# A change to a kernel

A Trainium2 kernel in raw Bass. Each change is traced through the code before it is run; then its result is given, and at the end why.

## The inputs

From the reference program:

~~~python
kernel_name = 'mk_seq_preln_d1_jaxref_r4_332231'
_drawn_inputs = setup_inputs
def setup_inputs(seed: int=0):
    np.random.seed(seed)
    _w = jnp.asarray
    def _L0_attn_setup():
        import jax, jax.numpy as jnp
        import numpy as np
        B, S, QD = (2, 1024, 512)
        H, D = (32, 64)
        INNER = H * D
        key = jax.random.key(seed)
        ks = jax.random.split(key, 6)
        scale = 1.0 / np.sqrt(QD)
        return {'hidden_states': jax.random.normal(ks[0], (B, S, QD), dtype=jnp.float32), 'Wq': jax.random.normal(ks[1], (QD, INNER), dtype=jnp.float32) * scale, 'Wk': jax.random.normal(ks[2], (QD, INNER), dtype=jnp.float32) * scale, 'Wv': jax.random.normal(ks[3], (QD, INNER), dtype=jnp.float32) * scale, 'Wo': jax.random.normal(ks[4], (INNER, QD), dtype=jnp.float32) * (1.0 / np.sqrt(INNER)), 'bo': jax.random.normal(ks[5], (QD,), dtype=jnp.float32) * 0.01}
    _L0_attn_in = _L0_attn_setup()
    def _L0_ffn_setup():
        import jax, jax.numpy as jnp
        import numpy as np
        E, TOP_K, D, H = (8, 2, 512, 352)
        B, S = (2, 512)
        key = jax.random.key(seed)
        ks = jax.random.split(key, 8)
        x = jax.random.normal(ks[0], (B, S, D), dtype=jnp.float32)
        gate_w = jax.random.normal(ks[1], (E, D), dtype=jnp.float32) * (1.0 / np.sqrt(D))
        gate_b = jax.random.normal(ks[2], (E,), dtype=jnp.float32) * 0.01
        bias = jnp.zeros((E,), dtype=jnp.float32)
        w1 = jax.random.normal(ks[3], (E, H, D), dtype=jnp.float32) * (1.0 / np.sqrt(D))
        b1 = jax.random.normal(ks[4], (E, H), dtype=jnp.float32) * 0.01
        w2 = jax.random.normal(ks[5], (E, D, H), dtype=jnp.float32) * (1.0 / np.sqrt(H))
        b2 = jax.random.normal(ks[6], (E, D), dtype=jnp.float32) * 0.01
        return {'x': x, 'gate_w': gate_w, 'gate_b': gate_b, 'bias': bias, 'w1': w1, 'b1': b1, 'w2': w2, 'b2': b2}
    _L0_ffn_in = _L0_ffn_setup()
    _d = {'L0_attn_hidden_states': _L0_attn_in['hidden_states'], 'L0_attn_Wq': _L0_attn_in['Wq'], 'L0_attn_Wk': _L0_attn_in['Wk'], 'L0_attn_Wv': _L0_attn_in['Wv'], 'L0_attn_Wo': _L0_attn_in['Wo'], 'L0_attn_bo': _L0_attn_in['bo'], 'L0_ffn_gate_w': _L0_ffn_in['gate_w'], 'L0_ffn_gate_b': _L0_ffn_in['gate_b'], 'L0_ffn_bias': _L0_ffn_in['bias'], 'L0_ffn_w1': _L0_ffn_in['w1'], 'L0_ffn_b1': _L0_ffn_in['b1'], 'L0_ffn_w2': _L0_ffn_in['w2'], 'L0_ffn_b2': _L0_ffn_in['b2']}
    _x0 = _d['L0_attn_hidden_states']
    _d['L0_attn_hidden_states'] = jax.random.normal(jax.random.fold_in(jax.random.key(seed), 1), (1, 2048, 512), dtype=_x0.dtype)
    del _x0
    return _d
def setup_inputs(seed=0):
    import zlib
    import numpy as np
    out = dict(_drawn_inputs(seed))
    spreads = {'L0_ffn_bias': (0.0, 0.1)}
    factors = {'L0_ffn_b1': 8.0, 'L0_ffn_b2': 8.0}
    for name, (base, spread) in spreads.items():
        noise = np.random.default_rng([zlib.crc32(name.encode()), seed]).standard_normal(out[name].shape)
        drawn = base * np.exp(spread * noise) if base else spread * noise
        out[name] = jnp.asarray(drawn.astype(out[name].dtype))
    for name, factor in factors.items():
        out[name] = (out[name] * factor).astype(out[name].dtype)
    return out
~~~

## The kernel

This version passes the check below. Parts that the changes do not touch are left out, as marked.

~~~python
from contextlib import ExitStack
import concourse.bass as bass
from concourse import mybir
F32 = mybir.dt.float32
F32R = mybir.dt.float32r
BF16 = mybir.dt.bfloat16
F16 = mybir.dt.float16
I32 = mybir.dt.int32
U16 = mybir.dt.uint16
U32 = mybir.dt.uint32
ALU = mybir.AluOpType
ACT = mybir.ActivationFunctionType
# ... lines 13 to 28 left out
EH = E * H
HB = 3
HR = H - 2 * P
W1T = EH // P
# ... lines 33 to 42 left out
def block_kernel(nc, x, Wq, Wk, Wv, Wo, bo, gate_w, gate_b, gbias, w1, b1, w2, b2, out):
# ... lines 44 to 123 left out
    b1T = sb("b1T", HB * E, M0 + 7552)
# ... lines 125 to 129 left out
    w2_hi = sb("w2_hi", E * HB * D, 88 * KB, F32R)
    w2_lo = sb("w2_lo", E * HB * D, 136 * KB, F32R)
    w1_at = [(n * KB) for n in (152, 154, 156, 158, 190, 192, *range(104, 122, 2), 134, 136, 194, 182, 184, 186, 188)]
    w1_in = [sb(f"w1_in{k}", D, w1_at[k]) for k in range(W1T)]
# ... lines 134 to 154 left out
    before = small_sb("before", P, BF16)
# ... lines 156 to 180 left out
    hT_hi = [sb("hT_hi0", HB * P, 186 * KB + 1408, F32R), sb("hT_hi1", HB * P, M0 + 5120, F32R)]
# ... lines 182 to 185 left out
    hT_lo = [sb("hT_lo0", HB * P, 195 * KB, F32R), sb("hT_lo1", HB * P, 195 * KB + 1536, F32R)]
# ... lines 187 to 190 left out
    with ExitStack() as ctx:
# ... lines 192 to 252 left out
        m_put = sem("m_put")
        m_hi_ready = sem("m_hi_ready")
        m_lo_ready = sem("m_lo_ready")
        wq_hi_ready = sem("wq_hi_ready")
        wq_lo_ready = sem("wq_lo_ready")
        s_xnTin = sem("s_xnTin")
        q_put = sem("q_put")
        q_ready = sem("q_ready")
        qs_ready = sem("qs_ready")
        qsT_put = sem("qsT_put")
        qsT_hi_ready = sem("qsT_hi_ready")
        qsT_lo_ready = sem("qsT_lo_ready")
        o_put = sem("o_put")
        s_xin = sem("s_xin")
        xb_ready = sem("xb_ready")
        x2_ready = sem("x2_ready")
        x2_stored = sem("x2_stored")
        xn2_ready = sem("xn2_ready")
        xp_ready = sem("xp_ready")
        s_xr = sem("s_xr")
        xr_zeroed = sem("xr_zeroed")
        zero_early = sem("zero_early")
        s_xr_last = sem("s_xr_last")
        dots_done = sem("dots_done")
        xn2T_put = sem("xn2T_put")
        xn2T_ready = sem("xn2T_ready")
        score_put = sem("score_put")
        score_ready = sem("score_ready")
        dump_stored = sem("dump_stored")
        zero_ready = sem("zero_ready")
        r_consts = sem("r_consts")
        top_done = sem("top_done")
        topi_done = sem("topi_done")
        top_kept = sem("top_kept")
        s_w1a = sem("s_w1a")
        s_w1b = sem("s_w1b")
        s_w1c = sem("s_w1c")
        s_w2 = [sem(f"s_w2{e}") for e in range(E)]
        b2_put = sem("b2_put")
        w_put = sem("w_put")
        w_hi_ready = sem("w_hi_ready")
        w_lo_ready = sem("w_lo_ready")
        neg_ready = sem("neg_ready")
        w_sub_put = sem("w_sub_put")
        w_act_ready = sem("w_act_ready")
        meta_filled = sem("meta_filled")
        s_meta = [sem(f"s_meta{i}") for i in range(2)]
        s_metain = sem("s_metain")
        meta_src_ready = sem("meta_src_ready")
        route_step = sem("route_step")
        mask_ready = sem("mask_ready")
        cum_ready = sem("cum_ready")
        rank_put = sem("rank_put")
        slot_ready = sem("slot_ready")
        table_step = sem("table_step")
        tiles_step = sem("tiles_step")
        up_to_ready = sem("up_to_ready")
        experts_ready = sem("experts_ready")
        after_ready = sem("after_ready")
        meta_put = sem("meta_put")
        ids_ready = sem("ids_ready")
        far_ready = sem("far_ready")
        tanh_ready = sem("tanh_ready")
        gates_ready = sem("gates_ready")
        hT_ones = sem("hT_ones")
        s_xt = [sem(f"s_xt{b}") for b in range(2)]
        rows_ready = sem("rows_ready")
        rec_lo = sem("rec_lo")
        rec_hi = sem("rec_hi")
        s_add = [sem(f"s_add{i}") for i in range(2)]
        gT_hi_ready = sem("gT_hi_ready")
        gT_lo_ready = sem("gT_lo_ready")
        h_put = sem("h_put")
        h_ready = sem("h_ready")
        hT_put = sem("hT_put")
        hT_ready = sem("hT_ready")
        hT_hi_ready = sem("hT_hi_ready")
        hT_lo_ready = sem("hT_lo_ready")
        y_put = sem("y_put")
        y_ready = sem("y_ready")
# ... lines 333 to 339 stand in the diff
            if k < W1T:
                return bank.rearrange("p (f n) -> p f n", f=FB), P, \
                    w1_to[:, :].rearrange("p (f n) -> p f n", f=FB)[:, :, k * P:(k + 1) * P]
            e, hb = divmod(k - W1T, HB)
            w = min(P, W2C - hb * P)
            at_ = (e * HB + hb) * D
            return bank[0:w], w, w2_to[0:w, at_:at_ + D]
        WK_SPLIT = ((2, 1), (3, 1), (4, 1), (5, 1), (8, 2), (9, 2), (10, 2), (11, 2), (13, 3), (14, 3), (15, 3), (15, 3))
        wk_blocks = lambda n: [(c, i % FB) for i, (m, c) in enumerate(WK_SPLIT) if m == n]
        WQ_SPLIT = ((2, 1), (2, 3), (3, 1), (3, 2))
        FIRST = ((0, 0), (0, 1), (1, 0), (1, 1), (0, 2), (1, 2), (0, 3), (1, 3))
        block = ctx.enter_context(nc.Block(no_gpsimd_drain=True))
        f = lambda a: a.bitcast(F32)
        wide = lambda a, n: a.unsqueeze(2).to_broadcast([P, a.shape[1], n])
        many = lambda a, n: a.unsqueeze(1).to_broadcast([P, n, a.shape[1]])
        by8 = lambda a: a.rearrange("p (n e) -> p n e", e=E)
        tiles_of, up_to, spare, past = (small[:, i * E:(i + 1) * E] for i in range(4))
        blocks = lambda a: a[:, :].rearrange("p (f n) -> p f n", f=FB)
        gw_bank = (pA[:, 0:512], pA[:, 512:1024], gw_late[:, 2 * D:3 * D])
        m_bank = lambda n: pA[:, 0:512] if isinstance(n, int) and n >= NP - 4 else pX[:, :]
        halves = lambda a: a[:, :].rearrange("p (a n) -> p a n", a=2)
        h_bank = lambda i, b: pA[:, 1024:1024 + H] if isinstance(i, int) and i == 0 else (pK[:, 0:H], pA[:, 0:H])[b]
        planes_of = lambda i, b: second if isinstance(i, int) and i in (1, 3) else xgT[b]
        hi_of = lambda i: gT_hi1 if isinstance(i, int) and i == 1 else gT_hi
        meta_bank = pA[:, 1536:1536 + 2 * TW]
        y_bank = (pK[:, 512:1024], pA[:, 512:1024])
        hT = pT[:, 0:HB * P]
        planes = lambda a: a[:, :].rearrange("p (h n) -> p h n", h=2)
        words = lambda a: a.bitcast(U16).rearrange("p (n h) -> p h n", h=2)
        @block.sync
        def _(sp):
            def load_wk(c):
                sp.dma_start(wk_in[:, :].rearrange("p (f n) -> p f n", f=FB),
                             Wk[:, c * CW:(c + 1) * CW].rearrange("(f p) n -> p f n", p=P)).then_inc(s_wk, 16)
            for g in range(4):
                for t in range(4 * g, 4 * g + 4):
                    sp.dma_start(xn[:, t * D:(t + 1) * D], x[t * P:(t + 1) * P, :]).then_inc(s_x[g] if t > 1 else (s_first, s_second)[t], 16)
                    if t == 0:
                        for b in range(FB):
                            sp.dma_start(wk_in[:, b * CW:(b + 1) * CW], Wk[b * P:(b + 1) * P, 0:CW]).then_inc(s_wk0[b], 16)
                if g == 0:
                    sp.dma_start(b1_in[:, :], b1).then_inc(s_b, 16)
                    sp.dma_start(b2_in[:, :], b2.rearrange("e (f n) -> (e f) n", n=P)).then_inc(s_b, 16)
                    sp.dma_start(gw_in[:, :], gate_w).then_inc(s_b, 16)
            sp.dma_start(bo_b[:, :], bo.partition_broadcast(P)).then_inc(s_small, 16)
            sp.dma_start(gb_b[:, :], gate_b.partition_broadcast(P)).then_inc(s_small, 16)
            sp.dma_start(gb2_b[:, :], gbias.partition_broadcast(P)).then_inc(s_small, 16)
            for c in range(1, NC):
                sp.wait_ge(wk_lo_ready, c * FB)
                load_wk(c)
            def load_wq(c):
                sp.dma_start(wk_in[:, :].rearrange("p (f n) -> p f n", f=FB),
                             Wq[:, c * CW:(c + 1) * CW].rearrange("(f p) n -> p f n", p=P)).then_inc(s_wq[c], 16)
            def load_pair(n, b):
                sp.dma_start(wv_in[:, b * D:(b + 1) * D].rearrange("p (f n) -> p f n", f=FB),
                             Wv[:, ds(n * P, P)].rearrange("(f p) n -> p f n", p=P)).then_inc(s_wv[b], 16)
                sp.dma_start(wo_in[:, b * D:(b + 1) * D], Wo[ds(n * P, P), :]).then_inc(s_wv[b], 16)
            load_pair(0, 0)
            load_pair(1, 1)
            sp.wait_ge(wk_lo_ready, NC * FB)
            load_wq(0)
            sp.wait_ge(xnT_ready, NT)
            for g in range(4):
                sp.dma_start(xnT_dram[4 * g:4 * g + 4].rearrange("t p n -> p t n"),
                             xnT[:, 4 * g * D:4 * (g + 1) * D].rearrange("p (t n) -> p t n", t=4)
                             ).then_inc(xnT_stored, 16)
            sp.wait_ge(zero_early, 1)
            with sp.Fori(1, NP // 2 - 2) as h:
                for b in range(2):
                    sp.wait_ge(m_put, 2 * h + (b - 1))
                    load_pair(2 * h + b, b)
                    sp.dma_start(xr_dram[ds((2 * h + (b - 2)) * (ZROWS * P), ZROWS * P), :].rearrange("(p r) (h n) -> p (r h) n", p=P, h=2),
                                 zero16[:, :].unsqueeze(1).to_broadcast([P, 2 * ZROWS, D])).then_inc(xr_zeroed, 16)
            def last_pair(n):
                sp.wait_ge(m_put, n - 1)
                load_pair(n, n % 2)
            def next_wq(c):
                sp.wait_ge(wq_hi_ready, 2 * c)
                sp.wait_ge(wq_lo_ready, 2 * c)
                load_wq(c)
# ... lines 420 to 484 left out
            load_w1(17, W1T, s_w1c)
# ... lines 486 to 491 left out
            sp.wait_ge(w_sub_put, 4)
# ... lines 493 to 497 left out
            sp.wait_ge(w_put, W1T)
            sp.wait_ge(w_sub_put, W1_SUBS)
# ... lines 500 to 522 left out
        def _(pool):
# ... lines 524 to 696 left out
            pool.wait_ge(w_put, W1T)
            pool.wait_ge(w_sub_put, W1_SUBS)
# ... lines 699 to 737 left out
        def _(act):
# ... lines 739 to 837 left out
            def act_steps(c, j, last):
                for i in range(4):
# ... lines 840 to 844 left out
                    if isinstance(c, int) and (j, i) in WQ_SPLIT:
# ... lines 846 to 849 left out
                        half_wq(*divmod(WQ_SPLIT.index((j, i)), 2))
# ... lines 851 to 1011 left out
            def w_hi(k):
                act.wait_ge(w_put, k + 1)
                src, rows, dst = w_step(k, w1_hi, w2_hi, w_bank(k))
                nc.scalar.copy(dst, src).then_inc(w_hi_ready, 1)
            def w_act_lo(k):
                act.wait_ge(w_sub_put, PE_STEPS.index(k) + 1)
# ... lines 1018 to 1032 left out
            for k in range(6, 40):
                w_hi(k)
                if k - 2 in PE_STEPS:
                    w_act_lo(k - 2)
            def act_rec(i, b):
                act.wait_ge(s_xt[b], 16 * (i // 2) + 16 if isinstance(i, int) else 8 * i + (16 - 8 * b))
                if isinstance(i, int) and i == 0:
                    act.wait_ge(w_put, W1T)
                    act.wait_ge(w_sub_put, W1_SUBS)
# ... lines 1042 to 1052 left out
            def act_h(i, b):
                act.wait_ge(h_put, i + 1)
                if isinstance(i, int) and i == 0:
                    act.wait_ge(w_put, WSTEPS - HB)
# ... lines 1057 to 1061 left out
            def act_silu(i, e):
# ... lines 1063 to 1065 left out
                for n in range(HB):
# ... lines 1067 to 1112 left out
        def _(dve):
# ... lines 1114 to 1231 left out
            def dve_chunk(c):
                for j in range(4):
                    for i in range(4):
# ... lines 1235 to 1240 left out
                        if isinstance(c, int) and (j, i) in WQ_SPLIT:
                            half_wq(*divmod(WQ_SPLIT.index((j, i)), 2))
# ... lines 1243 to 1351 left out
            dve_qsT(4, 0)
            dve_q(6, 3, 0)
            dve_m(N + 3)
            dve_qx(2, 0)
            dve_qsT(5, 1)
            dve_q(7, 3, 1)
            dve_qsT(6, 0)
            nc.vector.tensor_scalar(neg_ident[:, :], ident[:, :], -1.0, None, ALU.mult).then_inc(neg_ready, 1)
            def put_slot8(r, b):
                dve.wait_ge(rank_put, r + 1)
                dve.wait_ge(r_consts, 1)
                nc.vector.tensor_tensor(slot8[b][:, :], pT[:, 0:E], ebase[:, :], ALU.add).then_inc(slot_ready, 1)
            def x2_stats(t):
                residual(t)
                dve.wait_ge(x2_ready, t + 1)
                stats(x2[:, :], t + NT)
            dve_q(8, 0, 0)
            dve_qsT(7, 1)
            dve_qx(3, 1)
            dve_q(9, 1, 1)
            dve_qsT(8, 0)
            x2_stats(0)
            layernorm2(0)
            dve_q(10, 2, 0)
            dve_qsT(9, 1)
            x2_stats(1)
            dve_q(11, 3, 1)
            dve_qsT(10, 0)
            layernorm2(1)
            dve.wait_ge(s_gw, 32)
            dots(1, 0, 4)
            dve_q(12, 0, 0)
            dve_qsT(11, 1)
            dve_qx(4, 0)
            dve.wait_ge(s_small, 48)
            put_scores(0)
            dve_q(13, 1, 1)
            dve_qsT(12, 0)
            put_slot8(0, 0)
            dve.wait_ge(gw_put, 1)
            dots(1, 4, E)
            x2_stats(2)
            put_scores(1)
            dve_q(14, 2, 0)
            dve_qsT(13, 1)
            layernorm2(2)
            dve_q(15, 3, 1)
            dve_qsT(14, 0)
            put_slot8(1, 1)
            dots(2, 0, 4)
            def dve_tile(t, b):
                for c in range(NC):
                    m = 4 * t + c
                    if c == 2:
                        x2_stats(t - 1)
                    dve_q(m, c, c % 2)
                    dve_qsT(m - 1, (c - 1) % 2)
                    if c == 0:
                        if not (isinstance(t, int) and t == NT - 1):
                            dve_qx(t + 1, 1 - b)
                        dots(t - 2, 4, E)
                    if c == 1:
                        put_scores(t - 2)
                    if c == 2:
                        layernorm2(t - 1)
                    if c == 3:
                        put_slot8(t - 2, b)
                        dots(t - 1, 0, 4)
            with dve.Fori(2, NT // 2 - 1) as h:
                for b in range(2):
                    dve_tile(2 * h + b, b)
            dve_tile(NT - 2, 0)
            dve_tile(NT - 1, 1)
            dve_qsT(4 * NT - 1, 1)
            dots(NT - 2, 4, E)
            put_scores(NT - 2)
            x2_stats(NT - 1)
            layernorm2(NT - 1)
            dve.wait_ge(xn2_ready, NT)
            dve.wait_ge(s_xr, 32 * (NT - 2))
# ... lines 1432 to 1439 stand in the diff
            v = nc.vector
            lo_steps = lambda a, b: [w_lo(k) for k in range(a, b) if k in DVE_STEPS]
            def tiles_per_expert():
                c16 = cmp[:, 0:E * NT].rearrange("p (e k) -> p e k", e=E)
                c8 = by8(cmp[:, 0:E * E])
                v.tensor_copy(n_e[:, :], pT[:, E:2 * E]).then_inc(tiles_step, 1)
                dve.wait_ge(tiles_step, 1)
                v.tensor_tensor(c16, wide(n_e[:, :], NT), many(k128[:, :], E), ALU.is_gt).then_inc(tiles_step, 1)
                dve.wait_ge(tiles_step, 2)
                v.tensor_reduce(tiles_of, c16, AX_X, ALU.add).then_inc(tiles_step, 1)
                dve.wait_ge(tiles_step, 3)
                v.tensor_tensor(c8, by8(tri8[:, :]), many(tiles_of, E), ALU.mult).then_inc(tiles_step, 1)
                dve.wait_ge(tiles_step, 4)
                v.tensor_reduce(up_to, c8, AX_X, ALU.add).then_inc(up_to_ready, 1)
            put_slot8(NT - 2, 0)
            lo_steps(0, 6)
            put_scores(NT - 1)
            lo_steps(6, 11)
            put_slot8(NT - 1, 1)
            tiles_per_expert()
            lo_steps(11, 40)
            def hT_fill():
                v.memset(hT[96:128, 2 * P:3 * P], 0.0).then_inc(hT_ones, 1)
                dve.wait_ge(hT_ones, 1)
                v.memset(hT[96:97, 2 * P:3 * P], 1.0).then_inc(hT_ones, 1)
            def put_gates():
                dve.wait_ge(tanh_ready, 1)
                v.tensor_scalar(slot_gate[:, :], gate_e[:, :], -0.5, 0.5, ALU.mult, ALU.add).then_inc(gates_ready, 1)
            def dve_rec(i, b):
                dve.wait_ge(s_xt[b], 16 * (i // 2) + 16 if isinstance(i, int) else 8 * i + (16 - 8 * b))
                if isinstance(i, int) and i == 0:
                    dve.wait_ge(w_put, W1T)
                    dve.wait_ge(w_sub_put, W1_SUBS)
                else:
                    dve.wait_ge(gT_lo_ready, i)
                v.tensor_copy(words(gx[:, :])[:, 1, :], planes(planes_of(i, b))[:, 1, :]).then_inc(rec_hi, 1)
            def dve_gT(i):
                dve.wait_ge(gT_hi_ready, i + 1)
                if isinstance(i, int) and 0 < i < 3:
                    dve.wait_ge(h_put, i)
                lo(gT_lo[:, :], gx[:, :], hi_of(i)[:, :]).then_inc(gT_lo_ready, 1)
            def dve_hT(i, b):
                dve.wait_ge(hT_ready, i + 1)
                if not (isinstance(i, int) and i < 2):
                    dve.wait_ge(y_put, i - 1)
                v.tensor_copy(hT_hi[b][:, :], hT).then_inc(hT_hi_ready, 1)
                dve.wait_ge(hT_hi_ready, i + 1)
                lo(hT_lo[b][:, :], hT, hT_hi[b][:, :]).then_inc(hT_lo_ready, 1)
            def dve_y(i, b, added):
                dve.wait_ge(y_put, i + 1)
                if not (isinstance(i, int) and i < 2):
                    dve.wait_ge(s_add[b], added)
                v.tensor_scalar(y[b][:, :], y_bank[b], slot_gate[:, ds(i, 1)], None, ALU.mult).then_inc(y_ready, 1)
            dve_rec(0, 0)
            w_lo(40)
            dve_gT(0)
            w_lo(41)
            dve_rec(1, 1)
            for k in range(42, WSTEPS):
                w_lo(k)
            hT_fill()
            dve_gT(1)
            dve_rec(2, 0)
            dve_gT(2)
            dve_rec(3, 1)
            dve.wait_ge(after_ready, 1)
            dve_hT(0, 0)
            dve_gT(3)
            for b in range(2):
                dve.wait_ge(s_meta[b], 16 * NT)
            dve_hT(1, 1)
            dve.wait_ge(meta_put, 1)
            v.tensor_copy(slot_token[:, :], meta_bank[:, 0:TW]).then_inc(ids_ready, 1)
            v.tensor_copy(far[:, :], meta_bank[:, TW:2 * TW]).then_inc(far_ready, 1)
            dve_rec(4, 0)
            put_gates()
            dve.wait_ge(gates_ready, 1)
            dve_y(0, 0, 0)
            dve_hT(2, 0)
            dve_gT(4)
# ... lines 1520 to 1539 left out
        def _(pe):
# ... lines 1541 to 1582 left out
            for b in range(HB):
# ... lines 1584 to 1770 left out
            def raw(k, whole):
                bank = w_bank(k)
                for b in range(FB):
                    if k < W1T:
                        w, src = P, w1_in[k][:, b * P:(b + 1) * P]
                    else:
                        e, hb = divmod(k - W1T, HB)
# ... lines 1778 to 1782 left out
            def w_transpose(k):
# ... lines 1784 to 1792 left out
                if k - 6 in PE_STEPS:
                    pe.wait_ge(w_act_ready, PE_STEPS.index(k - 6) + 1)
                elif k - 6 in DVE_STEPS:
                    pe.wait_ge(w_lo_ready, DVE_STEPS.index(k - 6) + 1)
                if k >= W1T and (k - W1T) % HB == 0:
                    e = (k - W1T) // HB
                    pe.wait_ge(s_w2[e], 16)
                    pe.wait_ge(b2_put, e + 1 if e < 6 else E)
                raw(k, True).then_inc(w_put, 1)
            def subtract_hi(k):
# ... lines 1803 to 1805 left out
                nc.tensor.matmul(dst, neg_ident[0:rows, 0:rows], hi, start=False, stop=True).then_inc(w_sub_put, 1)
# ... lines 1807 to 1826 left out
            for k in range(8, 16):
                w_transpose(k)
                if k - 2 in PE_STEPS:
# ... lines 1830 to 1837 left out
            for k in range(16, WSTEPS - 2):
                w_transpose(k)
                if k - 2 in PE_STEPS:
                    subtract_hi(k - 2)
            def pe_h(i, b, e):
# ... lines 1843 to 1846 left out
                if i < 2:
                    pe.wait_ge(w_lo_ready, DVE_STEPS.index(44 if i else 40) + 1)
# ... lines 1849 to 1867 left out
            def pe_hT(i):
# ... lines 1869 to 1871 left out
                for n in range(HB):
# ... lines 1873 to 1875 left out
            def pe_y(i, b, e, ahead=None):
                following = None
                pe.wait_ge(hT_lo_ready, i + 1)
                if i < 2:
                    pe.wait_ge(w_lo_ready, len(DVE_STEPS))
                    pe.wait_ge(w_act_ready, len(PE_STEPS))
                else:
                    pe.wait_ge(y_ready, i - 1)
                for n in range(HB):
                    w = min(P, W2C - n * P)
                    hs = (hT_hi[b][0:w, n * P:(n + 1) * P], hT_lo[b][0:w, n * P:(n + 1) * P])
                    at_ = e * (HB * D) + n * D
                    last = three(y_bank[b], hs, (w2_hi[0:w, ds(at_, D)], w2_lo[0:w, ds(at_, D)]),
                                 n == 0, n == HB - 1)
# ... lines 1890 to 1933 left out
~~~

## The check

Each version is built for the chip and then run in the instruction-level simulator with its race detector on. The run must end, and the outputs must be finite and agree with the reference within bounds. A version can fail by a data race, a semaphore race, a deadlock, NaN or inf, wrong values, a read of memory that it has not written, or a refusal by the build. The simulator fills memory that was never written with NaN and refuses most reads of bytes that still belong to an earlier tile.

## Change 1, to the kernel above

~~~diff
--- before.py
+++ after.py
@@ -333,7 +333,7 @@
         w1_rows = w1.rearrange("e h d -> (e h) d")
         WSTEPS = W1T + E * HB
         w_bank = lambda k: (pK, pK, pA, pA, pA, pA)[k % 6][:, (0, 1, 0, 1, 2, 3)[k % 6] * 512:((0, 1, 0, 1, 2, 3)[k % 6] + 1) * 512]
-        PE_STEPS = [*range(4), 11, 15, 19, 22, 25, 31, 37]
+        PE_STEPS = [*range(4), 11, 16, 21, 27]
         W1_SUBS = sum(k < W1T for k in PE_STEPS)
         DVE_STEPS = [k for k in range(WSTEPS) if k not in PE_STEPS]
         def w_step(k, w1_to, w2_to, bank):
@@ -1432,8 +1432,6 @@
             nc.vector.tensor_copy(planes(xp), words(xn2[:, :])).then_inc(xp_ready, 1)
             def w_lo(k):
                 dve.wait_ge(w_hi_ready, k + 1)
-                if k == 32:
-                    dve.wait_ge(w_sub_put, PE_STEPS.index(31) + 1)
                 src, rows, dst = w_step(k, w1_lo, w2_lo, w_bank(k))
                 hi = w_step(k, w1_hi, w2_hi, w_bank(k))[2]
                 nc.vector.tensor_tensor(dst, src, f(hi), ALU.subtract).then_inc(w_lo_ready, 1)
~~~

### Trace

1. Hunk 1 changes `PE_STEPS` from eleven entries (0–3, 11, 15, 19, 22, 25, 31, 37) to eight (0–3, 11, 16, 21, 27). This moves steps between `w_sub_put`/`w_act_ready` and `w_lo_ready`. Hunk 2 removes the DVE wait in `w_lo(32)` on `w_sub_put` for step 31.

2. Counts. `W1T = 2816/128 = 22` and `WSTEPS = 22 + 24 = 46`. `W1_SUBS` was 7 (0–3, 11, 15, 19) and is 7 again (0–3, 11, 16, 21). `DVE_STEPS` grows from 35 to 38. `pe_y` uses `len(...)` for both lists, so its targets become 38 and 8. The literal `sp.wait_ge(w_sub_put, 4)` still means steps 0–3.

3. Is every PE step subtracted and drained once? PE handles 11 after `w_transpose(13)`, 16 after 18, 21 after 23 and 27 after 29. ACT runs `w_act_lo(k - 2)` in `range(6, 40)`: 11 after `w_hi(13)`, 16 after 18, 21 after 23, 27 after 29. Targets 5, 6, 7, 8 agree with PE order. Nothing is left for the tail.

4. Can the six-bank ring deadlock? `w_transpose(22)` waits for `w_act_ready >= 6`, from step 16, which needs only transposes through 18. `w_transpose(27)` waits for 7, `w_transpose(33)` for 8. `w_transpose(21)` now waits for DVE's step 15, queued beside 12–14, which already precede it. The ring closes.

5. The seventh subtraction used to follow `w_transpose(21)` and now follows `w_transpose(23)`. Transposes 22 and 23 need `s_w2[0]` and `b2_put >= 1`. Could SP or Pool supply these only after `w_sub_put >= 7`? The loads and the `b2_put` producer are left out. No printed line puts expert 0 behind that wait, so a cycle is not shown.

6. ACT and DVE reach their `W1_SUBS` waits after steps through 39. `dve_rec(0, 0)` follows `lo_steps(11, 40)`, and ACT's record function follows the loop. Both waits lie far behind `subtract_hi(21)`.

7. Does subtraction reread its input? The body of `subtract_hi` is partly left out, but the `raw(k, whole)` parameter and separate subtraction waits before reuse suggest it. For step 16, `w1_in[16]` is at 136 KB, shared with slot 0 of `w2_lo`, written by `w_lo(22)`. That write needs `w_put >= 23`; `subtract_hi(16)` precedes transpose 22 on PE. The Trainium skill's tensor page states that matmuls complete in program order, which closes it.

8. Step 21 uses `w1_in[21]` at 188–190 KB. The printed SP, Pool, ACT and DVE reuse waits include all seven subtractions, now including 21. The reread is covered there.

9. What did the removed wait protect? Slot 10 of `w2_lo`, at 156–158 KB, is written by `w_lo(32)`. Its wait concerned a late read by `subtract_hi(31)`. Step 31 is now a DVE step with only its first read, and PE performs that before `w_put = 33`, implied by `w_hi_ready >= 33`. Keeping the expression would also raise an error, since 31 is no longer in the list. Could the wait also have protected `raw(33)` through PE order? The address of the expert-3 input is left out, so no overlap is shown.

10. Step 27 is new: `divmod(5, 3)` gives expert 1, block 2. Earlier w2 PE steps were all block 0. A late reread happens after transpose 29, beside possible writes of `w2_hi` at 100–104 KB and `w2_lo` at 148–152 KB by steps 28 and 29. The expert-1 input address is left out; no printed allocation overlaps it there.

11. Are its shapes legal? The last block has the shortened row count `w`, and `neg_ident[0:rows, 0:rows]`, the destination and `hi` use the same count. The group's transpose has already written those quadrants, and `pe_y` contracts over the same short rows. Bank 27 % 6 = 3 is `pA[:, 512:1024]`. Transpose 33 waits for ACT to empty it.

12. Late steps 31 and 37 return to DVE. `w_transpose(37)` and `(43)` choose the `w_lo_ready` branch by computed index. `DVE_STEPS.index(40)` and `index(44)` still exist, and DVE's order still includes both. PSUM steps are handed over by semaphore, never by queue order alone.

13. Forecast: the computed counts and ring waits are consistent. The riskiest new access is step 27's late read of expert 1's input against the lo/hi writes of steps 28 and 29; its bank use is closed by `pe.wait_ge(w_act_ready, PE_STEPS.index(k - 6) + 1)`, while its SBUF address stays unseen. The printed lines favour a pass.

Verdict before the run: it passes the check (chance of passing: 79 in 100).

### Result

The version failed with a data race.

~~~text
RaceCondition: Single-core race (core 0)
WRITE(w2_lo_134) without proper synchronization with prior op READ(w2_in3_160) which is PE instruction #3851, but this WRITE is only synchronized with PE instructions through #3850.
Prior Instruction I-9231 :  PE Matmult wait:S[w_act_ready]>=8 out=[dt.float32@pA_set+512:[[2048, 97], [1, 128]]] in=[dt.float32@ident_98_set:[[128, 128], [1, 128]], dt.float32@w2_in3_160_set+256:[[1412, 128], [1, 97]]] start_tensor_calc=True stop_tensor_calc=False is_transpose=True tile_size=(128, 128) tile_position=(0, 0) 
Current Instruction I-6158 : DVE TensorTensor wait:S[w_hi_ready]>=33 out=[dt.float32r@w2_lo_134_set+5120:[[12288, 128], [1, 512]]] in=[dt.float32@pA_set:[[2048, 128], [1, 512]], dt.float32@w2_hi_133_set+5120:[[12288, 128], [1, 512]]] op=AluOpType.subtract  update:S[w_lo_ready]++1
~~~

## Trying a fix

Step 9 raised this overlap but dismissed it. The READ, PE #3851, is the first matmul of `raw(33)`: 33 - 22 = 11, expert 3, block 2, column 256, bank 3. The WRITE is `w_lo(32)`: slot 10, offset 5120. Its wait `w_hi_ready >= 33` implies only `w_put = 33`, through `raw(32)`, #3850. The old wait on `subtract_hi(31)`, issued after `w_transpose(33)`, also ordered `raw(33)`; hunk 2 removed it. Hunk 1 likewise made `w_lo(31)` an early DVE write, formerly ACT's after that subtraction. The repair must order expert 3's last read: `w_put >= W1T + 4 * HB = 34`. Waiting before step 31 covers 32 by DVE order; an overlap at slot 9 is not shown.

~~~diff
--- before.py
+++ after.py
@@ -1433,4 +1433,6 @@
             def w_lo(k):
                 dve.wait_ge(w_hi_ready, k + 1)
+                if k == 31:
+                    dve.wait_ge(w_put, W1T + 4 * HB)
                 src, rows, dst = w_step(k, w1_lo, w2_lo, w_bank(k))
                 hi = w_step(k, w1_hi, w2_hi, w_bank(k))[2]
~~~

Count 34 marks the end of `raw(33)`, so both DVE writes follow every read of `w2_in3`. The new wait cannot close a cycle on printed lines: transposes 30 to 32 need DVE steps 24 to 26, and 33 needs ACT's step 27. Later `w_put` increments follow in PE order. The remaining risk is a hidden fault: the late reread by `subtract_hi(27)`, or the early write of step 37, against unseen addresses. Chance of passing: 87 in 100.

The patched version passed the check.

The run confirms that the added wait closes the reported race under the simulator's check; the patched version was not run on a chip. The race is cured with more order than the message calls for: `w_lo(31)` is held until the end of `raw(33)` as well. No run shows a need for that; `if k == 32:` would be the narrower place, but the address of `w2_in3` stands in left-out lines. The rest of the change stands.

## Why change 1 failed

The deciding rule comes from the message: a write must be synchronized with the prior read. Before the change that order was a by-product, since PE issued the awaited subtraction only after the next-but-one transpose. The Trainium skill's architecture page calls unsynchronized access by independent engines a real hazard, so a chip could transpose overwritten weights; not run.

The trace in hindsight. Step 9 went wrong. It asked whether the wait protected `raw(33)` "through PE order", then concluded that "no overlap is shown". That treated a missing address as clearance, although the removed line was itself evidence.

The step had already read the wait as guarding step 31's late read against `w_lo(32)`. Step 31 is expert 3, block 0, so that reading puts expert 3's input under slot 10 of `w2_lo`. Steps 32 and 33 read the same expert's input, and the next move was to find a wait for each. Step 32 has one in `w_hi_ready` >= 33; step 33 lost its only printed one with the deleted line, and the patch gave it another.

Step 13 therefore named the wrong riskiest access: step 27's late read instead of step 33's ordinary read. The counts in steps 2 to 4 hold.

To carry over. When a cross-engine wait is deleted, list every access that its count covered through the producer's program order, including later blocks of the same input. For each one that conflicts on bytes, or in PSUM on bank and quadrant, with an access after the wait, find an order that remains.
